# A change to a kernel

A Trainium2 kernel in Tile for eight cores. Each change is traced through the code before it is run; then its result is given, and at the end why.

## The inputs

From the reference program:

~~~python
kernel_name = 'mk_xattn_ffn_d1_seqx_r2_4f4bd9'
~~~

The reference program's inputs, by name, type and shape, before any split over the cores:

~~~text
x: bfloat16 [8, 512, 2048]
ctx_4096: bfloat16 [8, 512, 2048]
L0_ffn_A_w: bfloat16 [512, 2048]
L0_ffn_B_w: bfloat16 [2048, 512]
L0_ffn_Wq_w: bfloat16 [16, 2048]
L0_ffn_keys: bfloat16 [64, 16]
~~~

## The kernel

This version passes the check below.

~~~python
import ml_dtypes
import numpy as np
import concourse.bass as bass
import concourse.tile as tile
from concourse import mybir
from concourse.replica_groups import get_dma_mask_from_physical
from concourse.libnrt import PhysicalAddress, logical_to_physical_core_id
F32 = mybir.dt.float32
I32 = mybir.dt.int32
F16 = mybir.dt.float16
BF16 = mybir.dt.bfloat16
ACT = mybir.ActivationFunctionType
ALU = mybir.AluOpType
AX = mybir.AxisListType
N = 512
D = 2048
CH = ((0, 256), (512, 512), (1024, 512), (1536, 512), (256, 256))
NCH = len(CH)
RSC = 64.0
def input_shard_spec():
    return {
        "x": (("core_a", "core_b", "hbm"), None, None),
        "ctx_4096": (("core_a", "core_b", "hbm"), None, None),
    }
def _mats():
    j = np.arange(256)
    f = np.arange(256)
    th0 = 2 * np.pi * f / N
    fs = f.astype(np.float64)
    fs[0] = 256
    ths = 2 * np.pi * fs / N
    th1 = 2 * np.pi * (f + 0.5) / N
    fwd = np.stack(
        [
            np.cos(np.outer(j + 0.5, th0)),
            np.sin(np.outer(j + 0.5, ths)),
            np.cos(np.outer(j + 0.5, th1)),
            np.sin(np.outer(j + 0.5, th1)),
        ]
    )
    cn = -2 * fwd[2].sum(0)
    c0 = np.zeros(256)
    c0[0] = 512
    tau = np.concatenate([np.arange(255, -1, -1), np.arange(256, N)]) - 1.0
    ir = 2 * np.cos(np.outer(th0, tau))
    ir[0] = 1
    ii = -2 * np.sin(np.outer(ths, tau))
    ii[0] = -np.cos(np.pi * tau)
    ic = np.concatenate([ir, ii]) * 1024 / N
    u = 256.0 - np.arange(256)
    w = 32 / (2 * N)
    a1 = 2 * np.cos(np.outer(th0, u))
    a1[0] = 1
    a2 = -2 * np.sin(np.outer(th1, u))
    b1 = -2 * np.sin(np.outer(ths, u))
    b1[0] = 0
    b2 = 2 * np.cos(np.outer(th1, u))
    b1[:, 0] = 0
    b2[:, 0] = 0
    ny = np.cos(np.pi * u)
    fwd = fwd.reshape(4, 2, 128, 256).transpose(2, 0, 1, 3)
    ic = ic.reshape(4, 128, N).transpose(1, 0, 2)
    inv = np.stack([np.concatenate([a1, a2]), np.concatenate([b1, b2])]) * w
    inv = inv.reshape(2, 4, 128, 256).transpose(2, 0, 1, 3)
    rows = np.concatenate([c0, cn, ny * w])[None]
    eye = np.eye(128)
    sq = np.stack([eye, -eye], axis=1)
    sqb = np.stack([eye, eye[::-1]], axis=1)
    h = np.float16
    return (
        np.ascontiguousarray(fwd).astype(h),
        np.ascontiguousarray(ic).astype(h),
        np.ascontiguousarray(inv).astype(h),
        rows.astype(h),
        np.ascontiguousarray(sq).astype(h),
        np.ascontiguousarray(sqb).astype(ml_dtypes.bfloat16),
    )
def kernel(tc, ins, outs):
    nc = tc.nc
    x, ctx = ins["x"], ins["ctx_4096"]
    Aw, Bw, Wq, keys = (ins["L0_ffn_" + k] for k in ("A_w", "B_w", "Wq_w", "keys"))
    out = outs[0]
    V, S, T, G, Y_ = nc.vector, nc.scalar, nc.tensor, nc.gpsimd, nc.sync
    pid = Y_.partition_id()
    h_fwd, h_ic, h_inv, h_rows, h_sq, h_sqb = [nc.inline_tensor(m, name=f"cmat{i}") for i, m in enumerate(_mats())]
    with tc.sbuf_pool(name="cst", bufs=1) as cst:
        rows = cst.tile([1, 768], F16, name="rows")
        sq = cst.tile([128, 2, 128], F16, name="sq")
        sqb = cst.tile([128, 2, 128], BF16, name="sqb")
        x1 = cst.tile([128, 4, D], BF16, name="x1")
        RT = cst.tile([128, 16, 65], F16, name="RT")
        keysn = cst.tile([64, 16], BF16, name="keysn")
        keysT = cst.tile([16, 64], F16, name="keysT")
        st1 = cst.tile([128, 4, 4, 6], F32, name="st1")
        xT = cst.tile([128, 4, 16, 129], BF16, name="xT")
        avg = cst.tile([128, 128], F16, name="avg")
        am = cst.tile([128, 64], F16, name="am")
        mv1 = cst.tile([128, 4, 2], F32, name="mv1")
        mh = cst.tile([128, 4], F32, name="mh")
        rs1 = cst.tile([128, 4], F32, name="rs1")
        nb1 = cst.tile([128, 4], F32, name="nb1")
        Ib, Jb = sqb[:, 0], sqb[:, 1]
        phf = tc.sbuf_pool(name="phf", bufs=1, side="right")
        pf = phf.__enter__()
        ph1 = tc.sbuf_pool(name="ph1", bufs=1)
        p1 = ph1.__enter__()
        fwd = p1.tile([128, 4, 2, 256], F16, name="fwd")
        ic = p1.tile([128, 4, N], F16, name="ic")
        inv = p1.tile([128, 2, 4, 256], F16, name="inv")
        v511 = p1.tile([1, D], BF16, name="v511")
        cxt = []
        ci = cst.tile([128, 8], I32, name="ci")
        ci2 = cst.tile([128, 16], I32, name="ci2")
        xi = cst.tile([128, 2], I32, name="xi")
        G.iota(xi[:], pattern=[[-128, 2]], base=255, channel_multiplier=-1)
        G.iota(ci2[:], pattern=[[-1024, 2], [1, 8]], base=2032, channel_multiplier=-8)
        G.iota(ci[:], pattern=[[-512, 2], [1, 4]], base=1016, channel_multiplier=-4)
        def gather(dst, src, idx):
            G.indirect_dma_start(out=dst, out_offset=None, in_=src, in_offset=bass.IndirectOffsetOnAxis(ap=idx, axis=0))
        def load_ctx(c):
            c0, w = CH[c]
            t = pf.tile([128, 4, w], BF16, name="cx", bufs=2)
            src = ctx[0].rearrange("t (c w) -> (t c) w", w=w)
            idx, per = (ci, 4) if w == 512 else (ci2, 8)
            for a in range(2):
                n = 128 - a
                j = a * per + c0 // w
                gather(t[0:n, a], src, idx[0:n, j : j + 1])
            Y_.dma_start(out=t[127:128, 1], in_=ctx[0, 511:512, c0 : c0 + w])
            Y_.dma_start(out=t[:, 2:4], in_=ctx[0, 255:511, c0 : c0 + w].rearrange("(a p) c -> p a c", p=128))
            return t
        xmq = pf.tile([128, 2, D], BF16, name="xmq")
        Y_.dma_start(out=xmq[:, 0], in_=x[0, 256:384, :])
        Y_.dma_start(out=xmq[:, 1], in_=x[0, 384:512, :])
        gather(x1[:, 0], x[0], xi[:, 0:1])
        gather(x1[:, 1], x[0], xi[:, 1:2])
        cxt.append(load_ctx(0))
        Y_.dma_start(out=rows[:], in_=h_rows[:, :])
        Y_.dma_start(out=v511[:], in_=ctx[0, 511:512, :])
        Y_.dma_start(out=keysn[:], in_=keys[:, :])
        Y_.dma_start(out=sq[:], in_=h_sq[:, :, :])
        for o in range(2):
            Y_.dma_start(out=fwd[:, 2 * o : 2 * o + 2], in_=h_fwd[:, 2 * o : 2 * o + 2])
        cxt.append(load_ctx(1))
        Y_.dma_start(out=ic[:], in_=h_ic[:, :, :])
        Y_.dma_start(out=inv[:], in_=h_inv[:, :, :, :])
        Y_.dma_start(out=x1[0:1, 2], in_=x[0, 511:512, :])
        Y_.dma_start(out=x1[1:128, 2], in_=x[0, 256:383, :])
        Y_.dma_start(out=x1[:, 3], in_=x[0, 383:511, :])
        Y_.dma_start(out=sqb[:], in_=h_sqb[:, :, :])
        wqn = xT[0:16, 3]
        Y_.dma_start(out=wqn[:, :, 0:128], in_=Wq[:, :].rearrange("r (a b) -> r a b", b=128))
        G.memset(mh[:], -0.5)
        G.memset(avg[:], 1.0 / 64)
        G.memset(xT[:, 0, :, 128:129], 1.0)
        G.memset(RT[:, :, 64:65], 1.0)
        pp = tc.psum_pool(name="pp", bufs=1, reuse_waits="tile")
        ps = pp.__enter__()
        def dft(dst, tag, ring, part, src, cs, scale, corr=None):
            m = 2 * ring + part
            def step(f):
                p = ps.tile([128, cs.stop - cs.start], F32, name=tag, bufs=2)
                fs = slice(f * 128, (f + 1) * 128)
                last = corr is None or (ring == 0 and f == 1)
                for k in range(2):
                    T.matmul(p[:], fwd[:, m, k, fs], src[:, k], start=(k == 0), stop=(k == 1 and last))
                if not last:
                    T.matmul(p[:], rows[0:1, 256 * ring + f * 128 : 256 * ring + (f + 1) * 128], v511[0:1, cs], start=False, stop=True)
                S.activation(dst[:, f], p[:], ACT.Copy, scale=scale)
            return [lambda: step(0), lambda: step(1)]
        def half(eng, tag, dst, a, b, c, d, add):
            t = (pf if tag == "ptmp" else p1).tile([128, 2, dst.shape[-1]], F16, name=tag, bufs=2)
            eng.tensor_mul(dst, a, b)
            eng.tensor_mul(t[:], c, d)
            (eng.tensor_add if add else eng.tensor_sub)(dst, dst, t[:])
        def xq(s):
            return x1[:, s] if s < 2 else xmq[:, s - 2]
        kk, Ps, cko = {}, {}, {}
        def keo(c):
            w, t = CH[c][1], cxt[c]
            ke = pf.tile([128, 2, w], F16, name="ke", bufs=2)
            ko = pf.tile([128, 2, w], F16, name="ko", bufs=2)
            E = V if c == 1 else G
            E.tensor_add(ke[:], t[:, 2:4], t[:, 0:2])
            E.tensor_sub(ko[:], t[:, 2:4], t[:, 0:2])
            cko[c] = ke, ko
        def kdft(c):
            c0, w = CH[c]
            cs = slice(c0, c0 + w)
            ke, ko = cko[c]
            kh = p1.tile([128, 9, w], F16, name="kh", bufs=3)
            Cp, Ck, Sk, Cn, Sn = kh[:, 0:3:2], kh[:, 1:3], kh[:, 3:5], kh[:, 5:7], kh[:, 7:9]
            kk[c] = Ck, Sk, Cp, Cn, Sn
            def fix():
                G.tensor_copy(kh[:, 0], kh[:, 1])
                G.tensor_copy(kh[0:1, 0], kh[0:1, 3])
                G.memset(kh[0:1, 3], 0.0)
            cc = dft(Ck, "mf", 0, 0, ke, cs, 1 / 32, corr=True)
            ss = dft(Sk, "mf", 0, 1, ko, cs, 1 / 32)
            s0 = ss[0]
            ss[0] = lambda: (s0(), fix())
            return cc + ss + dft(Cn, "mf", 1, 0, ke, cs, 1 / 32, corr=True) + dft(Sn, "mf", 1, 1, ko, cs, 1 / 32)
        def qpre(c):
            c0, w = CH[c]
            cs = slice(c0, c0 + w)
            qn = pf.tile([128, 4, w], F16, name="qn", bufs=1)
            for s in range(4):
                if c > 1 and s > 1:
                    S.activation(qn[:, s], xq(s)[:, cs], ACT.Identity, bias=nb1[:, s : s + 1], scale=rs1[:, s : s + 1])
                else:
                    V.tensor_scalar(qn[:, s], xq(s)[:, cs], rs1[:, s : s + 1], nb1[:, s : s + 1], ALU.mult, ALU.add)
            qe = pf.tile([128, 2, w], F16, name="qe", bufs=2)
            qo = pf.tile([128, 2, w], F16, name="qo", bufs=2)
            V.tensor_add(qe[:], qn[:, 2:4], qn[:, 0:2])
            ei = (V if c < 2 else G).tensor_sub(qo[:], qn[:, 2:4], qn[:, 0:2])
            qh = pf.tile([128, 2, 2, w], F16, name="qh", bufs=2)
            cko[c] = qe, qo, qh
            return ei
        def qdft(c):
            c0, w = CH[c]
            cs = slice(c0, c0 + w)
            qe, qo, qh = cko[c]
            return dft(qh[:, 0], "mf", 0, 0, qe, cs, 1 / 32) + dft(qh[:, 1], "mf", 0, 1, qo, cs, 1 / 32)
        def qprod(c):
            Ck, Sk, Cp, Cn, Sn = kk[c]
            qh = cko[c][2]
            P = p1.tile([128, 2, 2, CH[c][1]], F16, name="P", bufs=2)
            Ps[c] = P
            return [
                lambda: half(V, "ptmp", P[:, 0], qh[:, 0], Ck, qh[:, 1], Sk, True),
                lambda: half(V, "ptmp", P[:, 1], qh[:, 0], Sk, qh[:, 1], Cp, False),
            ]
        wts, tst = {}, {}
        def corr(c, i):
            cp = ps.tile([128, N], F32, name="cp", bufs=3)
            tst[c, i] = cp
            for k in range(4):
                T.matmul(cp[:], Ps[c][:, k // 2, k % 2, i * 128 : i * 128 + 128], ic[:, k], start=(k == 0), stop=(k == 3))
        def top(c, i):
            cp = tst[c, i]
            m16 = p1.tile([128, 16], F32, name="m16", bufs=3)
            scr = p1.tile([128, N], F32, name="scr", bufs=2)
            nb = p1.tile([128, 2], F32, name="sm", bufs=3)
            ew = p1.tile([128, N], F16, name="ew", bufs=3)
            V.max(m16[:, 0:8], cp[:])
            V.tensor_scalar(nb[:, 0:1], m16[:, 0:1], -1.0, None, ALU.mult)
            V.match_replace(scr[:], m16[:, 0:8], cp[:], -3.0e38)
            S.activation(ew[:], cp[:], ACT.Exp, bias=nb[:, 0:1])
            V.max(m16[:, 8:16], scr[:])
            tst[c, i] = cp, ew, m16, nb[:, 1:2]
        def maskw(c, i):
            cp, ew, m16, lz = tst[c, i]
            sg = p1.tile([128, N], F16, name="sg", bufs=3)
            dg = p1.tile([128, 2, 128], F16, name="dg", bufs=3)
            V.scalar_tensor_tensor(sg[:], cp[:], m16[:, 11:12], ew[:], ALU.is_ge, ALU.mult, accum_out=lz)
            V.reciprocal(lz, lz)
            S.activation(dg[:], sq[:], ACT.Copy, scale=lz)
            tst[c, i] = sg, dg
        def flip(c, i):
            sg, dg = tst[c, i]
            if i == 0:
                wts[c] = p1.tile([128, 4, CH[c][1]], F16, name="wt", bufs=2)
            wp = ps.tile([128, 4, 128], F32, name="wp", bufs=1)
            for o in range(2):
                for a in range(2):
                    M = sg[:, 256 + a * 128 : 384 + a * 128]
                    F = sg[:, a * 128 : a * 128 + 128]
                    T.matmul(wp[:, 2 * o + a], M, dg[:, 0], start=True, stop=False)
                    T.matmul(wp[:, 2 * o + a], F, dg[:, o], start=False, stop=True)
            S.activation(wts[c][:, :, i * 128 : i * 128 + 128], wp[:], ACT.Copy)
        bk = {}
        def wdft(c):
            c0, w = CH[c]
            cs = slice(c0, c0 + w)
            wt = wts[c]
            wh = p1.tile([128, 4, 2, w], F16, name="wh", bufs=2)
            bk[c] = wh
            r = []
            t2 = "mf" if c == NCH - 1 else "mb"
            for ring in (1, 0):
                r += dft(wh[:, 2 * ring], "mb", ring, 0, wt[:, 0:2], cs, 1.0)
                r += dft(wh[:, 2 * ring + 1], t2, ring, 1, wt[:, 2:4], cs, 1.0)
            return r
        def yprod(c):
            w = CH[c][1]
            Ck, Sk, Cp, Cn, Sn = kk[c]
            wh = bk[c]
            Y = p1.tile([128, 4, 2, w], F16, name="Y", bufs=2)
            bk[c] = Y
            zt = p1.tile([128, 2, w], F16, name="gtmp", bufs=2)
            return [
                lambda: G.tensor_mul(Y[:, 1], Cn, wh[:, 3]),
                lambda: half(V, "ytmp", Y[:, 3], Cn, wh[:, 2], Sn, wh[:, 3], True),
                lambda: G.tensor_mul(zt[:], Sn, wh[:, 2]),
                lambda: half(V, "ytmp", Y[:, 2], Cp, wh[:, 1], Sk, wh[:, 0], False),
                lambda: G.tensor_sub(Y[:, 1], Y[:, 1], zt[:]),
                lambda: half(V, "ytmp", Y[:, 0], Ck, wh[:, 0], Sk, wh[:, 1], True),
            ]
        def inverse(c):
            c0, w = CH[c]
            Y = bk[c]
            tab = p1.tile([128, 2, 2, w], F16, name="tab", bufs=2)
            bk[c] = tab
            def step(ab, i):
                isl = slice(i * 128, (i + 1) * 128)
                pa = ps.tile([128, w], F32, name="mb", bufs=2)
                if ab == 0:
                    T.matmul(pa[:], rows[0:1, 512 + i * 128 : 640 + i * 128], Y[0:1, 2, 0], start=True, stop=False)
                for k in range(4):
                    T.matmul(pa[:], inv[:, ab, k, isl], Y[:, 2 * ab + k // 2, k % 2], start=(k == 0 and ab == 1), stop=(k == 3))
                S.activation(tab[:, ab, i], pa[:], ACT.Copy)
            return [lambda ab=ab, i=i: step(ab, i) for ab in (1, 0) for i in range(2)]
        def finish(c):
            c0, w = CH[c]
            cs = slice(c0, c0 + w)
            tab = bk[c]
            ts = p1.tile([128, 2, w], F16, name="ts", bufs=1)
            if c == NCH - 1:
                with tc.high_priority():
                    V.tensor_add(ts[:, 0], tab[:, 0, 0], tab[:, 1, 0])
                    V.tensor_add(x1[:, 0, cs], x1[:, 0, cs], ts[:, 0])
                    turn(c, ((0,),))
                V.tensor_add(ts[:, 1], tab[:, 0, 1], tab[:, 1, 1])
            else:
                V.tensor_add(ts[:], tab[:, 0], tab[:, 1])
            V.tensor_sub(tab[:, 0], tab[:, 0], tab[:, 1])
            (V if c >= NCH - 2 else G).tensor_copy(tab[0:1, 0, 0], v511[0:1, cs])
            a = 1 if c == NCH - 1 else 0
            V.tensor_add(x1[:, a:2, cs], x1[:, a:2, cs], ts[:, a:2])
            V.tensor_add(x1[:, 2:4, cs], x1[:, 2:4, cs], tab[:, 0])
        def turn(c, groups=((0, 1), (2, 3)), pool=None, tag="mf"):
            c0, w = CH[c]
            nk = w // 128
            for rr in groups:
                nr = len(rr)
                tp = (pool or ps).tile([128, nr, nk, 128], BF16, name=tag, bufs=2)
                for i, r in enumerate(rr):
                    for k in range(nk):
                        ch = c0 + k * 128
                        T.transpose(tp[:, i, k], x1[:, r, ch : ch + 128], Jb if r < 2 else Ib)
                S.copy(xT[:, rr[0] : rr[0] + nr, c0 // 128 : c0 // 128 + nk, 0:128], tp[:])
        late = [CH[-1][0] // 128 + i for i in range(CH[-1][1] // 128)]
        KO = [k for k in range(16) if k not in late] + late
        hd = {}
        def scores(r, ks):
            sp = hd[r][0]
            for k in ks:
                xk = xT[:, r, k, 0:128]
                T.matmul(sp[:, 128:256], xk, xk, start=(k == KO[0]), stop=False)
                T.matmul(sp[:, 0:65], xk, RT[:, k], start=False, stop=(k == KO[-1]))
        def zt(r, n):
            zp = hd[r][1]
            return zp[:, n] if r > 0 or n < 3 else hd[r][2][:, 256:385]
        def zs(r, ks):
            nt = 128 if r > 0 else 129
            for n in range(4):
                for k in ks:
                    T.matmul(
                        zt(r, n),
                        AT[:, k, n * 128 : (n + 1) * 128],
                        xT[:, r, k, 0:nt],
                        start=(n in ((0,) if r > 0 else (0, 3)) and k == KO[0]),
                        stop=(n >= (3 if r > 0 else 2) and k == KO[-1]),
                    )
        def centre():
            p = ps.tile([128, 64], F32, name="mf", bufs=2)
            for k in range(16):
                T.matmul(p[:], avg[:], RT[:, k, 0:64], start=(k == 0), stop=(k == 15))
            S.activation(am[:], p[:], ACT.Copy, scale=64.0 / D)
            V.tensor_sub(RT[:, :, 0:64], RT[:, :, 0:64], am[:].unsqueeze(1).to_broadcast([128, 16, 64]))
        with tc.high_priority():
            sq1 = cst.tile([128, 2, 2], F32, name="sq1")
            for i, s in enumerate((3,)):
                jk = pf.tile([128, 4, 512], F16, name="qn", bufs=1)
                S.activation(jk[:].rearrange("p a b -> p (a b)"), xq(s), ACT.Copy, accum_out=sq1[:, i, 0:1])
                jk = pf.tile([128, 4, 512], F16, name="qn", bufs=1)
                S.activation(jk[:].rearrange("p a b -> p (a b)"), xq(s), ACT.Square, accum_out=sq1[:, i, 1:2])
            for s in (2, 0, 1):
                for g in range(4):
                    V.bn_stats(st1[:, s, g], xq(s)[:, g * 512 : (g + 1) * 512])
                V.bn_aggr(mv1[:, s], st1[:, s])
            for i, s in enumerate((3,)):
                V.tensor_scalar(mv1[:, s], sq1[:, i], 1.0 / D, None, ALU.mult)
                m2 = cst.tile([128, 1], F32, name="m2", bufs=2)
                V.tensor_mul(m2[:], mv1[:, s, 0:1], mv1[:, s, 0:1])
                V.tensor_sub(mv1[:, s, 1:2], mv1[:, s, 1:2], m2[:])
            V.tensor_scalar(rs1[:], mv1[:, :, 1], 1e-5, None, ALU.add)
            powi = G.tensor_tensor(rs1[:], rs1[:], mh[:], op=ALU.pow)
            nbi = V.scalar_tensor_tensor(nb1[:], mv1[:, :, 0], -1.0, rs1[:], ALU.mult, ALU.mult)
        def run(steps):
            for f in steps:
                f()
        def span(steps, i, n):
            return steps[len(steps) * i // n : len(steps) * (i + 1) // n]
        def router_weights():
            kp = ps.tile([16, 64], BF16, name="wp", bufs=1)
            T.transpose(kp[:], keysn[:], Ib[0:64, 0:64])
            V.tensor_copy(keysT[:], kp[:])
            for g in range(2):
                rp = ps.tile([128, 8, 64], F32, name="cp", bufs=3)
                for k in range(8):
                    T.matmul(rp[:, k], wqn[:, g * 8 + k, 0:128], keysT[:], start=True, stop=True)
                S.activation(RT[:, g * 8 : g * 8 + 8, 0:64], rp[:], ACT.Copy, scale=RSC)
        def load_weights():
            phf.__exit__(None, None, None)
            phw = tc.sbuf_pool(name="phw", bufs=1, side="right", reuse_waits="tile")
            pw = phw.__enter__()
            AT = pw.tile([128, 16, N], BF16, name="AT")
            BT = pw.tile([128, 4, D], BF16, name="BT")
            Y_.dma_start_transpose(out=AT[:], in_=Aw[:, :])
            Y_.dma_start_transpose(out=BT[:], in_=Bw[:, :])
            return phw, AT, BT
        if True:
            keo(0)
            with tc.issue_after(powi.ins):
                run(kdft(0))
            qi = qpre(0)
            run(qdft(0))
            run(qprod(0))
            with tc.issue_after(qi.ins):
                keo(1)
            for c in range(NCH - 1):
                nt = CH[c][1] // 128
                nxt, prv = c + 1 < NCH, c > 0
                if c == 0:
                    corr(c, 0)
                ks = kdft(c + 1) if nxt else []
                ws = wdft(c - 1) if prv else []
                ys, qs, iv, qp = [], [], [], []
                for i in range(nt):
                    if i + 1 < nt:
                        corr(c, i + 1)
                    top(c, i)
                    if i == 0:
                        run(ws)
                        run(ks[:2])
                    if i == nt // 2 - 1:
                        run(ks[2:])
                        if prv:
                            ys = yprod(c - 1)
                            run(ys[:2])
                        if nxt:
                            qpre(c + 1)
                            qs = qdft(c + 1)
                    if i == nt // 2:
                        run(qs)
                        run(ys[2:4])
                    if i > 0:
                        flip(c, i - 1)
                    if i == nt - 1:
                        run(ys[4:])
                        if nxt:
                            qp = qprod(c + 1)
                            run(qp[:1])
                        if prv:
                            iv = inverse(c - 1)
                            run(iv[:2])
                    maskw(c, i)
                run(qp[1:])
                run(iv[2:])
                flip(c, nt - 1)
                if nxt:
                    corr(c + 1, 0)
                if prv:
                    finish(c - 1)
                    turn(c - 1)
                if c == 0:
                    router_weights()
                if c + 2 < NCH:
                    with tc.issue_after(powi.ins):
                        cxt.append(load_ctx(c + 2))
                        keo(c + 2)
                if c + 2 == NCH:
                    phw, AT, BT = load_weights()
            c = NCH - 1
            corr(c, 1)
            top(c, 0)
            ws = wdft(c - 1)
            run(ws[:4])
            top(c, 1)
            run(ws[4:])
            maskw(c, 0)
            maskw(c, 1)
            flip(c, 0)
            flip(c, 1)
            ys = yprod(c - 1)
            run(ys)
            iv = inverse(c - 1)
            ws = wdft(c)
            run(ws[:1] + iv[:1] + ws[1:4] + iv[1:2] + ws[4:])
            run(iv[2:])
            run(yprod(c))
            centre()
            finish(c - 1)
            turn(c - 1, ((0, 1),))
            run(inverse(c))
            hd[0] = (
                ps.tile([128, 256], F32, name="cp", bufs=3),
                ps.tile([128, 3, 129], F32, name="cp", bufs=3),
                ps.tile([128, 512], F32, name="cp", bufs=3),
            )
            scores(0, KO[:10])
            zs(0, KO[:10])
            finish(c)
            scores(0, KO[10:])
            turn(c - 1, ((2, 3),))
            zs(0, KO[10:])
        pp.__exit__(None, None, None)
        ph1.__exit__(None, None, None)
        with (
            tc.sbuf_pool(name="ph2", bufs=1, reuse_waits="tile") as p2,
            tc.psum_pool(name="pq", bufs=1, reuse_waits="tile") as pq,
        ):
            quarters = [(0, 512), (512, 1024), (1024, 1536), (1536, 2048)]
            order = (0, 2, 1, 3)
            pieces = {r: quarters for r in order}
            pieces[0] = [(0, 256), (256, 512)] + quarters[1:]
            land = {(r, lo): p2.tile([128, 7, hi - lo], BF16, name=f"land{r}_{lo}") for r in order for lo, hi in pieces[r]}
            lands = [t[:] for t in land.values()]
            os = [p2.tile([128, D], BF16, name=f"o{r}") for r in range(4)]
            mv2 = p2.tile([128, 4, 5], F32, name="mv2")
            asum = p2.tile([128, 4], F32, name="asum")
            t0 = pq.tile([128, 1, 2, 128], BF16, name="op", bufs=2)
            z1 = pq.tile([128, 4, 128], F32, name="zp", bufs=2)
            queue, held = [], []
            def ffn(r, between):
                sp, zp = hd[r][:2]
                sc = p2.tile([128, 3, 64], F32, name="scs", bufs=2)
                m8 = p2.tile([128, 20], F32, name="m8", bufs=2)
                jk = p2.tile([128, 128], F32, name="jk", bufs=1)
                sqs, nm, rr, r2, mu = (mv2[:, r, i : i + 1] for i in range(5))
                V.tensor_scalar(mu, sp[:, 64:65], -64.0 / D, None, ALU.mult)
                dmu = p2.tile([128, 128], F16, name="dmu", bufs=1)
                V.tensor_scalar(dmu[:], sq[:, 0], mu, None, ALU.mult)
                mp = hd[r][2][:, 0:128] if r == 0 else pq.tile([128, 128], F32, name="gp", bufs=1)[:]
                T.matmul(mp, avg[:], dmu[:], start=True, stop=True)
                mub = p2.tile([128, 128], F32, name="mub", bufs=1)
                S.copy(mub[:], mp)
                V.tensor_scalar(nm, sp[:, 64:65], -RSC * RSC / D / D, None, ALU.mult)
                V.tensor_tensor_reduce(jk[:], sp[:, 128:256], Ib, RSC * RSC / D, RSC * RSC * 1e-5, ALU.mult, ALU.add, sqs)
                V.scalar_tensor_tensor(rr, sp[:, 64:65], nm, sqs, ALU.mult, ALU.add)
                G.tensor_tensor(rr, rr, mh[:, 0:1], op=ALU.pow)
                V.max(m8[:, 0:8], sp[:, 0:64])
                V.tensor_scalar(sc[:, 0], sp[:, 0:64], m8[:, 0:1], None, ALU.subtract)
                V.match_replace(sc[:, 1], m8[:, 0:8], sp[:, 0:64], -3.0e38)
                V.max(m8[:, 8:16], sc[:, 1])
                S.activation(sc[:, 2], sc[:, 0], ACT.Exp, scale=rr)
                V.tensor_scalar(r2, rr, 2.0 * RSC, None, ALU.mult)
                V.scalar_tensor_tensor(sc[:, 1], sp[:, 0:64], m8[:, 15:16], sc[:, 2], ALU.is_ge, ALU.mult, accum_out=m8[:, 17:18])
                V.reciprocal(m8[:, 18:19], m8[:, 17:18])
                ge = p2.tile([128, 64, 8], BF16, name="ge", bufs=2)
                V.tensor_scalar(ge[:], sc[:, 1].unsqueeze(2).to_broadcast([128, 64, 8]), m8[:, 18:19], r2, ALU.mult, ALU.mult)
                gp = pq.tile([128, 4, 128], F32, name="gp", bufs=1)
                gef = ge[:].rearrange("p e r -> p (e r)")
                for n in range(4):
                    T.matmul(gp[:, n], gef[:, n * 128 : (n + 1) * 128], Ib, start=True, stop=True)
                if r == 0:
                    turn(NCH - 1, ((2,), (1,), (3,)), pq, "op")
                if r == 0:
                    V.tensor_copy(asum[:, 0:3], zp[:, :, 128])
                    V.tensor_copy(asum[:, 3:4], hd[r][2][:, 384:385])
                zf = p2.tile([128, 4, 128], F32, name="zf", bufs=1)
                for n in range(4):
                    V.scalar_tensor_tensor(zf[:, n], mub[:], asum[:, n : n + 1], zt(r, n)[:, 0:128], ALU.mult, ALU.add)
                zg = p2.tile([128, 4, 128], BF16, name="zg", bufs=2)
                V.tensor_mul(zg[:], zf[:], gp[:])
                o = os[r]
                for q in range(4):
                    op = pq.tile([128, 512], F32, name="oq" if q % 3 == 1 else "op", bufs=1 if q % 3 == 1 else 2)
                    cuts = [c for c in pieces[r] if c[0] // 512 == q]
                    for lo, hi in cuts:
                        po = op[:, lo - q * 512 : hi - q * 512]
                        for n in range(4):
                            T.matmul(po, zg[:, n], BT[:, n, lo:hi], start=(n == 0), stop=(n == 3 and r >= 2))
                        if r < 2:
                            T.matmul(po, Jb, x1[:, r, lo:hi], start=False, stop=True)
                            S.copy(o[:, lo:hi], po)
                        else:
                            V.tensor_add(o[:, lo:hi], po, x1[:, r, lo:hi])
                        send(o[:, lo:hi], land[r, lo])
                        queue.append((o[:, lo:hi].unsqueeze(1), slice(0, 1), r, slice(lo, hi)))
                        held.append((land[r, lo][:], slice(1, 8), r, slice(lo, hi)))
                        if r > 0 or q >= 1:
                            queue.append(held.pop(0))
                        for st in queue:
                            store(*st)
                        queue.clear()
                    if q == 1:
                        between()
                for st in held:
                    store(*st)
                held.clear()
            def store(src, ranks, r, cols):
                if r < 2:
                    parts = [(0, 128, 128 - 128 * r)]
                elif r == 3:
                    parts = [(0, 128, 383)]
                else:
                    parts = [(0, 1, 511), (1, 112, 256), (113, 15, 368)]
                for p0, n, t0 in parts:
                    Y_.dma_start(
                        out=out[ranks, t0 : t0 + n, cols].rearrange("b t c -> t b c"),
                        in_=src[p0 : p0 + n],
                        cond=(pid == 0),
                    )
            sent = [0]
            def send(src, dst):
                sem = cc.sems[sent[0]]
                for arm in tc.SwitchCoreId([mybir.EngineType.Pool], n=256):
                    rank = arm.logical % 8
                    l0 = arm.logical - rank
                    pas = [
                        PhysicalAddress.from_phys(logical_to_physical_core_id(l0 + k, arm.node_id_4), node_id=arm.node_id_4)
                        for k in range(8)
                    ]
                    pa = pas[0]
                    masks = [get_dma_mask_from_physical(p.phys, pa.phys) for p in pas]
                    if rank == 0:
                        if sent[0] == 0:
                            cc.wait_entry_barrier(synchronizes=lands)
                        cc.wait_inc(sem, sum(m.bit_count() for m in masks[1:]), acquire=[dst[:]])
                    else:
                        cc.remote_dma(
                            dst[:, rank - 1],
                            src,
                            remote_sem=sem,
                            pid=pa.pnc,
                            routing_id=pa.rid,
                            local_sem=cc.sems[len(lands)],
                            dma_engine_mask=masks[rank],
                        )
                        if sent[0] == len(lands) - 1:
                            cc.wait_inc(cc.sems[len(lands)], masks[rank].bit_count() * len(lands), acquire_for_writing=[t[:] for t in os])
                sent[0] += 1
            with tc.collective(replica_groups=[list(range(8))], shared_outs=lands, sems=len(lands) + 1) as cc:
                for r, nx in zip(order, order[1:] + (None,)):
                    if nx is None:
                        ffn(r, lambda: None)
                        break
                    hd[nx] = (
                        pq.tile([128, 256], F32, name="sc", bufs=2),
                        pq.tile([128, 4, 128], F32, name="zp", bufs=2) if r else z1,
                    )
                    ffn(r, lambda: scores(nx, KO))
                    zs(nx, KO)
        phw.__exit__(None, None, None)
~~~

## The check

Each version is built for the chip and then run in the instruction-level simulator with its race detector on. The run must end, and the outputs must be finite and agree with the reference within bounds. A version can fail by a data race, a semaphore race, a deadlock, NaN or inf, wrong values, a read of memory that it has not written, or a refusal by the build. The simulator fills memory that was never written with NaN and refuses most reads of bytes that still belong to an earlier tile. Tile gives a tile its slot at its first write; tiles of one tag take their slots in the order in which the code first writes them, while other ready work may be reordered; a deadlock over slots is found when the kernel is built.

## Change 1, to the kernel above

~~~diff
--- before.py
+++ after.py
@@ -505,12 +505,11 @@
             scores(0, KO[10:])
             turn(c - 1, ((2, 3),))
             zs(0, KO[10:])
-        pp.__exit__(None, None, None)
+            hd[2] = (ps.tile([128, 256], F32, name="mb", bufs=2), ps.tile([128, 4, 128], F32, name="mb", bufs=2))
+            scores(2, KO[:10])
+            zs(2, KO[:10])
         ph1.__exit__(None, None, None)
-        with (
-            tc.sbuf_pool(name="ph2", bufs=1, reuse_waits="tile") as p2,
-            tc.psum_pool(name="pq", bufs=1, reuse_waits="tile") as pq,
-        ):
+        with tc.sbuf_pool(name="ph2", bufs=1, reuse_waits="tile") as p2:
             quarters = [(0, 512), (512, 1024), (1024, 1536), (1536, 2048)]
             order = (0, 2, 1, 3)
             pieces = {r: quarters for r in order}
@@ -520,11 +519,10 @@
             os = [p2.tile([128, D], BF16, name=f"o{r}") for r in range(4)]
             mv2 = p2.tile([128, 4, 5], F32, name="mv2")
             asum = p2.tile([128, 4], F32, name="asum")
-            t0 = pq.tile([128, 1, 2, 128], BF16, name="op", bufs=2)
-            z1 = pq.tile([128, 4, 128], F32, name="zp", bufs=2)
+            gates_of = {}
             queue, held = [], []
-            def ffn(r, between):
-                sp, zp = hd[r][:2]
+            def gates(r):
+                sp = hd[r][0]
                 sc = p2.tile([128, 3, 64], F32, name="scs", bufs=2)
                 m8 = p2.tile([128, 20], F32, name="m8", bufs=2)
                 jk = p2.tile([128, 128], F32, name="jk", bufs=1)
@@ -532,12 +530,12 @@
                 V.tensor_scalar(mu, sp[:, 64:65], -64.0 / D, None, ALU.mult)
                 dmu = p2.tile([128, 128], F16, name="dmu", bufs=1)
                 V.tensor_scalar(dmu[:], sq[:, 0], mu, None, ALU.mult)
-                mp = hd[r][2][:, 0:128] if r == 0 else pq.tile([128, 128], F32, name="gp", bufs=1)[:]
+                mp = hd[r][2][:, 0:128] if r == 0 else ps.tile([128, 512], F32, name="wp", bufs=1)[:, 0:128]
                 T.matmul(mp, avg[:], dmu[:], start=True, stop=True)
-                mub = p2.tile([128, 128], F32, name="mub", bufs=1)
+                mub = p2.tile([128, 128], F32, name="mub", bufs=2)
                 S.copy(mub[:], mp)
+                V.tensor_tensor_reduce(jk[:], sp[:, 128:256], Ib, RSC * RSC / D, RSC * RSC * 1e-5, ALU.mult, ALU.add, sqs)
                 V.tensor_scalar(nm, sp[:, 64:65], -RSC * RSC / D / D, None, ALU.mult)
-                V.tensor_tensor_reduce(jk[:], sp[:, 128:256], Ib, RSC * RSC / D, RSC * RSC * 1e-5, ALU.mult, ALU.add, sqs)
                 V.scalar_tensor_tensor(rr, sp[:, 64:65], nm, sqs, ALU.mult, ALU.add)
                 G.tensor_tensor(rr, rr, mh[:, 0:1], op=ALU.pow)
                 V.max(m8[:, 0:8], sp[:, 0:64])
@@ -550,23 +548,27 @@
                 V.reciprocal(m8[:, 18:19], m8[:, 17:18])
                 ge = p2.tile([128, 64, 8], BF16, name="ge", bufs=2)
                 V.tensor_scalar(ge[:], sc[:, 1].unsqueeze(2).to_broadcast([128, 64, 8]), m8[:, 18:19], r2, ALU.mult, ALU.mult)
-                gp = pq.tile([128, 4, 128], F32, name="gp", bufs=1)
+                gp = ps.tile([128, 512], F32, name="wp", bufs=1)[:].rearrange("p (n t) -> p n t", n=4)
                 gef = ge[:].rearrange("p e r -> p (e r)")
                 for n in range(4):
                     T.matmul(gp[:, n], gef[:, n * 128 : (n + 1) * 128], Ib, start=True, stop=True)
+                gates_of[r] = mub, gp
+            def ffn(r, between):
+                mub, gp = gates_of[r]
+                zf = p2.tile([128, 4, 128], F32, name="zf", bufs=1)
+                zg = p2.tile([128, 4, 128], BF16, name="zg", bufs=2)
+                for n in range(4):
+                    z = zt(r, n)
+                    a = z[:, 128:129] if r == 0 else asum[:, n : n + 1]
+                    V.scalar_tensor_tensor(zf[:, n], mub[:], a, z[:, 0:128], ALU.mult, ALU.add)
+                for n in range(4):
+                    V.tensor_mul(zg[:, n], zf[:, n], gp[:, n])
                 if r == 0:
-                    turn(NCH - 1, ((2,), (1,), (3,)), pq, "op")
-                if r == 0:
-                    V.tensor_copy(asum[:, 0:3], zp[:, :, 128])
-                    V.tensor_copy(asum[:, 3:4], hd[r][2][:, 384:385])
-                zf = p2.tile([128, 4, 128], F32, name="zf", bufs=1)
-                for n in range(4):
-                    V.scalar_tensor_tensor(zf[:, n], mub[:], asum[:, n : n + 1], zt(r, n)[:, 0:128], ALU.mult, ALU.add)
-                zg = p2.tile([128, 4, 128], BF16, name="zg", bufs=2)
-                V.tensor_mul(zg[:], zf[:], gp[:])
+                    V.tensor_copy(asum[:, 0:3], hd[0][1][:, :, 128])
+                    V.tensor_copy(asum[:, 3:4], hd[0][2][:, 384:385])
                 o = os[r]
                 for q in range(4):
-                    op = pq.tile([128, 512], F32, name="oq" if q % 3 == 1 else "op", bufs=1 if q % 3 == 1 else 2)
+                    op = ps.tile([128, 512], F32, name="cp" if q == 1 else "mf", bufs=3 if q == 1 else 2)
                     cuts = [c for c in pieces[r] if c[0] // 512 == q]
                     for lo, hi in cuts:
                         po = op[:, lo - q * 512 : hi - q * 512]
@@ -633,14 +635,22 @@
                             cc.wait_inc(cc.sems[len(lands)], masks[rank].bit_count() * len(lands), acquire_for_writing=[t[:] for t in os])
                 sent[0] += 1
             with tc.collective(replica_groups=[list(range(8))], shared_outs=lands, sems=len(lands) + 1) as cc:
+                gates(0)
+                turn(NCH - 1, ((2,),))
+                scores(2, KO[10:])
+                turn(NCH - 1, ((1,), (3,)))
                 for r, nx in zip(order, order[1:] + (None,)):
                     if nx is None:
                         ffn(r, lambda: None)
                         break
-                    hd[nx] = (
-                        pq.tile([128, 256], F32, name="sc", bufs=2),
-                        pq.tile([128, 4, 128], F32, name="zp", bufs=2) if r else z1,
-                    )
-                    ffn(r, lambda: scores(nx, KO))
-                    zs(nx, KO)
+                    if nx != 2:
+                        tag, n = ("cp", 3) if nx == 1 else ("mb", 2)
+                        hd[nx] = (ps.tile([128, 256], F32, name=tag, bufs=n), ps.tile([128, 4, 128], F32, name=tag, bufs=n))
+                    def between():
+                        if nx != 2:
+                            scores(nx, KO)
+                        gates(nx)
+                    ffn(r, between)
+                    zs(nx, KO if nx != 2 else KO[10:])
+        pp.__exit__(None, None, None)
         phw.__exit__(None, None, None)
~~~

### Trace

1. Hunks in diff order.
- Before `ph1.__exit__`: `pp.__exit__` goes; `hd[2]` takes two "mb" tiles; `scores(2, KO[:10])` and `zs(2, KO[:10])` are added.
- The `pq` pool goes, so `ps` serves to the end. `t0` and `z1` go; `gates_of` is new.
- `ffn` is split: `gates(r)` makes `mub` (bufs 1→2) and `gp` (tag "wp"); `mp` for r>0 is also "wp". `nm` and the reduce swap places.
- New `ffn`: `zf` takes its scalar from PSUM when r is 0, `zg` is multiplied slice by slice, the `asum` copies move after it, and `op` uses "cp" for q=1, otherwise "mf".
- Driver: `gates(0)`, the turns and `scores(2, KO[10:])` come ahead of the loop; `hd[1]` is "cp", `hd[3]` is "mb"; `between` calls `gates(nx)`; `pp.__exit__` comes after the SBUF block.

2. PSUM space. The tags of `ps` are mf 2, cp 3, wp 1, mb 2: 8 banks, the whole PSUM. New tiles are at most 512 fp32, 2 KiB, one bank each, and no tag changes its bufs. With `pq` gone nothing else asks for banks.

3. Are the inputs of the early `scores(2, KO[:10])` written? `late` is [2, 3], so KO is 0, 1, 4..15, 2, 3 and KO[:10] is 0, 1, 4..11. Trips c=1, 2, 3 of the main loop call `turn(c - 1)` for chunks 0, 1, 2, which are k 0-1, 4-7, 8-11 with both groups, row 2 included. `RT` has been centred, and `AT` was loaded in trip c=3. KO[10:] is 12..15, 2, 3: `turn(c - 1, ((2, 3),))` gives 12..15 and `turn(NCH - 1, ((2,),))` gives 2 and 3, both ahead of the second half. Every block has a writer.

4. Split accumulation in the `hd[2]` banks. In `scores`, `start=(k == KO[0])` is true on one matmul, which clears its bank's bits; the 0:65 columns then find clear bits and overwrite. The second call has no start and adds. In `zs(2, ...)` only n=0, k=0 starts; n=1..3 overwrite first, then add. The later `zs(nx, KO if nx != 2 else KO[10:])` never starts again. By the Trainium skill's PSUM page, another start in the same bank would lose the partial sum; each of these tiles has its own bank, and no other matmul targets them in between.

5. "mb" slots. The last earlier "mb" tiles are the four of `inverse(c)`, each read by `S.activation(tab[:, ab, i], pa[:], ACT.Copy)`, which precedes `hd[2]` in the code. `sp2` and `zp2` then hold both slots. `sp3` is first written by `scores(3, KO)` in `between` of `ffn(1)`; `sp2` was last read in `gates(2)`, during `ffn(0)`. `zp3` is first written after `ffn(1)`; `zp2` was last read in `ffn(2)`. No wait points forward.

6. "cp" slots. `hd[0]` holds all three when `ffn(0)` reaches q=1. Is one free? `sp0` has its last reader in `gates(0)`, ahead of the loop, so the fourth tile takes that slot. `zp0` and `hd[0][2]` are released by the `asum` copies, which stand before the q loop. In the trip of `ffn(2)`: op1, then `sp1`, then `zp1`, three slots, all earlier holders finished. In `ffn(1)`, op1 takes the slot of op1 of `ffn(2)`, already copied out. In `ffn(3)`, `sp1` has been consumed as well. Calling `tile()` for `hd[1]` before op1 is harmless, since a slot is given at the first write.

7. "wp" has one slot: a deadlock here? First uses in order: gp0; then mp2 and gp2 in `gates(2)` after q=1 of `ffn(0)`. gp0's last reader is `V.tensor_mul(zg[:, n], zf[:, n], gp[:, n])`, before the q loop, so mp2 can have the slot. mp2 is read by `S.copy(mub[:], mp)`, ahead of gp2. gp2 is read at the head of `ffn(2)`, before `gates(1)`; the same holds for gp1 and `gates(3)`. The chain always runs forward.

8. "mf" slots. Turns for (2), (1), (3) are each copied by `S.copy(xT...)`; then op0, op2, op3 are each emptied by `S.copy` or `V.tensor_add`. Two slots suffice; no mf tile is held across another's need.

9. Operands of `V.scalar_tensor_tensor(zf[:, n], mub[:], a, z[:, 0:128], ...)`: for r=0 both `a` and `z` lie in PSUM. The skill's PSUM page allows one PSUM tensor input and says pointer scalars do not count; `mub` is SBUF. Column 128 exists: `zp0` is [128, 3, 129], and n=3 gives `hd[0][2][:, 384:385]`. All operands start at partition 0. The `zg` multiply has one PSUM input. GpSimd's `pow` works on `mv2` and `mh`, both SBUF.

10. `asum` for r=2, 1, 3: written in `ffn(0)` from the same columns as before, and read only from `ffn(2)` on. The swap of `nm` and the reduce touches separate columns of `mv2`, both ahead of the `rr` instruction.

11. `mp` for r=0 starts a matmul in `hd[0][2]`, the bank of z for n=3. Does the bit clear hurt? `zs(0, KO[10:])` has finished adding there by code order, and a start clears bits without touching data; columns 256:385 survive until `zf` and `asum` read them.

12. SBUF total per partition, small tiles rounded to 32 bytes. cst: 1536+512+512+16384+2080+32+128+384+16512+256+128 = 38464, plus mv1, mh, rs1, nb1 128, indices 128, sq1 32, m2 64: 38816. AT and BT: 32768. lands 114688, os 16384. mv2 96, asum 32, scs 1536, m8 192, jk 512, dmu 256, mub 1024, ge 2048, zf 2048, zg 2048: 9792. Sum 212448 against about 212,800: a few hundred bytes spare. Tight, but within the stated size; smaller builder allocations are not visible in the printed lines.

13. Pool exits and Pool-queue waits. `ph1` now closes while `pp` is open; `phf` already closes that way, and the later work uses cst, phw and p2 tiles. On rank 0 the `pow` of `gates(2)` sits behind the receive waits of r=0's pieces q0 and q1. The peers' sends do not depend on rank 0's `gates(2)`, so those waits end.

14. Other reuse: `mub` with two bufs covers r and nx; `sc`, `m8` and `ge` have two as well, and `jk` and `dmu` are consumed inside each `gates`. `between` is called within its own trip, so `nx` is the right row. `gates_of[r]` is set before every `ffn(r)`.

15. Weighing. No fault is established. The riskiest new access is the accumulation in `zp2` kept open from before `ph1` closes until after `ffn(0)`; the single start in `zs` and the two dedicated "mb" slots close it. What remains is the narrow SBUF margin. The forecast is a pass.

Verdict before the run: it passes the check (chance of passing: 86 in 100).

### Result

The version passed the check.

## Why change 1 passed

A near version deadlocked:

~~~text
concourse.bass_interp.DeadlockException: Deadlock detected!
Core 0, ins I-1794, BassTilePoolBoundary (release boundary of pool pp) from kernel.py::511 deadlocked waiting for instruction I-2737, InstTensorScalarPtr from kernel.py::545 to complete in instruction I-1794
Core 0, ins I-1794, BassTilePoolBoundary (release boundary of pool pp) from kernel.py::511 deadlocked waiting for instruction I-3318, InstTensorScalarPtr from kernel.py::570 to complete in instruction I-1794
Core 0, ins I-1794, BassTilePoolBoundary (release boundary of pool pp) from kernel.py::511 deadlocked waiting for instruction I-2741, InstTensorScalarPtr from kernel.py::549 to complete in instruction I-1794
[cut]
~~~

From that version to this one (the hunks that bear on the fault; 4 others are left out):

~~~diff
--- before.py
+++ after.py
@@ -509,10 +509,6 @@
             scores(2, KO[:10])
             zs(2, KO[:10])
-        pp.__exit__(None, None, None)
         ph1.__exit__(None, None, None)
-        with (
-            tc.sbuf_pool(name="ph2", bufs=1, reuse_waits="tile") as p2,
-            tc.psum_pool(name="pq", bufs=1, reuse_waits="tile") as pq,
-        ):
+        with tc.sbuf_pool(name="ph2", bufs=1, reuse_waits="tile") as p2:
             quarters = [(0, 512), (512, 1024), (1024, 1536), (1536, 2048)]
             order = (0, 2, 1, 3)
@@ -644,11 +637,14 @@
             with tc.collective(replica_groups=[list(range(8))], shared_outs=lands, sems=len(lands) + 1) as cc:
                 gates(0)
-                turn(NCH - 1, ((2,),), pq, "op")
+                turn(NCH - 1, ((2,),))
                 scores(2, KO[10:])
-                turn(NCH - 1, ((1,), (3,)), pq, "op")
+                turn(NCH - 1, ((1,), (3,)))
                 for r, nx in zip(order, order[1:] + (None,)):
                     if nx is None:
                         ffn(r, lambda: None)
                         break
+                    if nx != 2:
+                        tag, n = ("cp", 3) if nx == 1 else ("mb", 2)
+                        hd[nx] = (ps.tile([128, 256], F32, name=tag, bufs=n), ps.tile([128, 4, 128], F32, name=tag, bufs=n))
                     def between():
                         if nx != 2:
@@ -657,3 +653,4 @@
                     ffn(r, between)
                     zs(nx, KO if nx != 2 else KO[10:])
+        pp.__exit__(None, None, None)
         phw.__exit__(None, None, None)
~~~

The easiest break is the lifetime of pool `pp`. Row 2's tiles come from `ps`, are written by `scores(2, KO[:10])` and `zs(2, KO[:10])`, and are finished and read only inside the collective, by `scores(2, KO[10:])`, `gates(2)`, row 2's second `zs` call and `ffn(2)`.

The near version called `pp.__exit__` straight after the first half and opened `pq`, which reuses those banks. Its message shows "release boundary of pool pp" waiting for `InstTensorScalarPtr` instructions to complete. These are likely row 2's reads in `gates` and `ffn`; the message names no row and is cut. They in turn depended on work behind the boundary: `turn(NCH - 1, ((2,),), pq, "op")` writes the `xT` blocks that `scores(2, KO[10:])` needs, and its PSUM tile comes from `pq`. The boundary thus waits for readers that wait for the boundary.

Here `pp.__exit__` follows the whole loop, and that turn uses `ps` under "mf", so tile reuse replaces the boundary of `pp` on these banks. Those slot chains run forward.

The earlier passing kernel also read `hd[0]` after `pp.__exit__`, but row 0's scores and z were complete by then, and its reads of them needed no `pq` result. The rule, that a pool boundary waits for every access to its tiles, is inferred from the message, which names only three instructions before its cut.

On a chip. No chip run of this version is shown, and a pass in the simulator leaves that open.

The trace in hindsight. The forecast was right. Steps 5 to 8 decided it: the slot chains of mb, cp, wp and mf all run forward, which is what replaces the boundary. The lifetime of `pp` itself was only noted, in steps 1, 2 and 13; step 15 named the open accumulation in `zp2` as riskiest instead.

Step 13 is false in "sits behind the receive waits of r=0's pieces q0 and q1": `cc.wait_inc` is called there without `block_collective=True`, so it executes nothing and holds no engine; later accesses to the `acquire=` buffers wait.

Step 12's sum recounts to 212448, a few hundred bytes below about 212,800. The pass settles its doubt about smaller builder allocations: the kernel fitted.

To carry over. When a tile is carried past the point where its pool closes, check that no remaining write or read of it depends on a tile from a pool opened on the released space; otherwise the pool boundary and those accesses wait on each other.
